# A change to a kernel

A Trainium2 kernel in raw Bass. Each change is traced through the code before it is run; then its result is given, and at the end why.

## The inputs

From the reference program:

~~~python
kernel_name = 'mk_cond_resid_d1_seqx_r2_4bcdfd'
_drawn_inputs = setup_inputs
def setup_inputs(seed: int=0):
    np.random.seed(seed)
    _w = jnp.asarray
    def _rec_inputs():
        import jax
        import jax.numpy as jnp
        _rk = jax.random.key(seed)
        x = 4.136e-05 + 0.9999 * jax.random.normal(jax.random.fold_in(_rk, 1), (32, 512, 512), jnp.float32)
        _lenS = 512 - jax.random.randint(jax.random.fold_in(_rk, 7), (32,), 0, max(1, 512 // 4) + 1, jnp.int32)
        _lenS2 = 512 - jax.random.randint(jax.random.fold_in(_rk, 8), (32,), 0, max(1, 512 // 4) + 1, jnp.int32)
        cond_1024 = -0.00608245 + 1.00131 * jax.random.normal(jax.random.fold_in(_rk, 11), (32, 512), jnp.float32)
        return (x, cond_1024)
    x, cond_1024 = _rec_inputs()
    def _L0_cond_setup():
        import jax, jax.numpy as jnp
        import numpy as np
        B, T, D_IN, V_IN, E = (64, 128, 512, 512, 512)
        key = jax.random.key(seed)
        ks = jax.random.split(key, 16)
        s = 0.01
        return {'video': jax.random.normal(ks[0], (B, V_IN), jnp.float32), 'seq': jax.random.normal(ks[1], (B, T, D_IN), jnp.float32), 'W_z': jax.random.normal(ks[2], (D_IN, E), jnp.float32) * s, 'U_z': jax.random.normal(ks[3], (E, E), jnp.float32) * s, 'C_z': jax.random.normal(ks[4], (V_IN, E), jnp.float32) * s, 'b_z': jnp.zeros((E,), jnp.float32), 'W_r': jax.random.normal(ks[5], (D_IN, E), jnp.float32) * s, 'U_r': jax.random.normal(ks[6], (E, E), jnp.float32) * s, 'C_r': jax.random.normal(ks[7], (V_IN, E), jnp.float32) * s, 'b_r': jnp.zeros((E,), jnp.float32), 'W': jax.random.normal(ks[8], (D_IN, E), jnp.float32) * s, 'U': jax.random.normal(ks[9], (E, E), jnp.float32) * s, 'C': jax.random.normal(ks[10], (V_IN, E), jnp.float32) * s, 'b': jnp.zeros((E,), jnp.float32)}
    _L0_cond_all = _L0_cond_setup()
    _L0_cond_in = {k: v for k, v in _L0_cond_all.items() if k in ('W_z', 'U_z', 'C_z', 'b_z', 'W_r', 'U_r', 'C_r', 'b_r', 'W', 'U', 'C', 'b')}
    del _L0_cond_all
    return {'x': x, 'cond_1024': cond_1024, 'L0_cond_W_z': _L0_cond_in['W_z'], 'L0_cond_U_z': _L0_cond_in['U_z'], 'L0_cond_C_z': _L0_cond_in['C_z'], 'L0_cond_b_z': _L0_cond_in['b_z'], 'L0_cond_W_r': _L0_cond_in['W_r'], 'L0_cond_U_r': _L0_cond_in['U_r'], 'L0_cond_C_r': _L0_cond_in['C_r'], 'L0_cond_b_r': _L0_cond_in['b_r'], 'L0_cond_W': _L0_cond_in['W'], 'L0_cond_U': _L0_cond_in['U'], 'L0_cond_C': _L0_cond_in['C'], 'L0_cond_b': _L0_cond_in['b']}
def setup_inputs(seed=0):
    import zlib
    import numpy as np
    out = dict(_drawn_inputs(seed))
    spreads = {'L0_cond_b_z': (0.0, 0.8), 'L0_cond_b_r': (0.0, 0.8), 'L0_cond_b': (0.0, 0.1)}
    factors = {'L0_cond_W_z': 3.823,
     'L0_cond_U_z': 8.0,
     'L0_cond_C_z': 4.656,
     'L0_cond_W_r': 8.0,
     'L0_cond_U_r': 8.0,
     'L0_cond_C_r': 8.0}
    for name, (base, spread) in spreads.items():
        noise = np.random.default_rng([zlib.crc32(name.encode()), seed]).standard_normal(out[name].shape)
        drawn = base * np.exp(spread * noise) if base else spread * noise
        out[name] = jnp.asarray(drawn.astype(out[name].dtype))
    for name, factor in factors.items():
        out[name] = (out[name] * factor).astype(out[name].dtype)
    return out
~~~

## The kernel

This version passes the check below.

~~~python
import concourse.bass as bass
from concourse import mybir
from contextlib import ExitStack
def conditioned_gru_residual_kernel(nc, x, cond, W_z, U_z, C_z, b_z, W_r, U_r, C_r, b_r, W_h, U_h, C_h, b_h, out):
    f32, f16 = mybir.dt.float32, mybir.dt.float16
    ALU, ACT = mybir.AluOpType, mybir.ActivationFunctionType
    B, T, D = x.shape
    E = U_z.shape[1]
    P = 128
    J = P // B
    Q = P // B
    N = E // J
    G = 3
    R, C, Z = 0, 1, 2
    RC = slice(R, C + 1)
    SET = 4
    BLOCK = 8
    BODY = 8
    BUFS = 2
    STEPS = BLOCK * BODY
    PASSES = T // STEPS
    SLOTS = 4
    MULS = 2 * Q * J
    BEFORE_C = 5
    X_TURN = 2
    assert D == E and J * N == E and Q * B == N and T % STEPS == 0
    x_rows = x.rearrange("b (n t) (j e) -> n j b t e", t=BLOCK, j=J)
    out_rows = out.rearrange("b (n t) (j e) -> n j b t e", t=BLOCK, j=J)
    ctx = ExitStack()
    with ctx:
        def sb(name, shape, dt=f32):
            return ctx.enter_context(nc.sbuf_tensor(name, shape, dt))
        def sem(name):
            return ctx.enter_context(nc.semaphore(name))
        def pair(name):
            return [sem(f"{name}{j}") for j in range(2)]
        u = sb("u", [P, G, Q, E])
        w = sb("w", [P, G, Q, E])
        c_w = sb("c_w", [P, G, Q, E])
        x_nat = [sb(f"x_nat{n}", [P, BLOCK, N]) for n in range(BUFS)]
        result = [sb(f"result{n}", [P, BLOCK, N]) for n in range(BUFS)]
        x_t = [sb(f"x_t{k}", [P, SET, N]) for k in range(2)]
        state = sb("state", [P, SLOTS, N])
        h_t = sb("h_t", [P, N])
        reset = sb("reset", [P, N])
        reset_t = sb("reset_t", [P, N])
        gate_r, gate_z, gate_c = sb("gate_r", [P, N]), sb("gate_z", [P, N]), sb("gate_c", [P, N])
        keep, kept, taken = sb("keep", [P, N]), sb("kept", [P, N]), sb("taken", [P, N])
        cond_nat = sb("cond_nat", [P, N])
        cond_t = sb("cond_t", [P, N])
        bias = sb("bias", [P, G, N])
        base = sb("base", [P, G, N])
        zeros = sb("zeros", [P, SET * N], f16)
        rc_bank = [[ctx.enter_context(nc.psum_tensor(f"rc_bank{k}{h}", [P, 2, 2, N], f32)) for h in range(2)]
                   for k in range(2)]
        z_bank = [ctx.enter_context(nc.psum_tensor(f"z_bank{k}", [P, SET, N], f32)) for k in range(2)]
        base_cell = [rc_bank[1][0][:, 0, 0], rc_bank[1][1][:, 0, 0], z_bank[1][:, 0]]
        def cell(k, g, c):
            return z_bank[k][:, c] if g == Z else rc_bank[k][c // 2][:, c % 2, g]
        s_state_zero, s_zeros = sem("s_state_zero"), sem("s_zeros")
        s_cond_in, s_bias_in = sem("s_cond_in"), sem("s_bias_in")
        s_c_in, s_w_in, s_u_in = ([sem(f"{n}{g}") for g in range(G)] for n in ("s_c_in", "s_w_in", "s_u_in"))
        s_cond_t, s_base_mm, s_base, s_bits = sem("s_cond_t"), sem("s_base_mm"), sem("s_base"), sem("s_bits")
        x_in, result_out = pair("x_in"), pair("result_out")
        x_t_ready = sem("x_t_ready")
        rc_seeded, z_seeded = sem("rc_seeded"), sem("z_seeded")
        r_mm, z_mm, c_mm = sem("r_mm"), sem("z_mm"), sem("c_mm")
        r_gate, z_keep, z_gate, c_gate = sem("r_gate"), sem("z_keep"), sem("z_gate"), sem("c_gate")
        reset_ready, reset_t_ready = sem("reset_ready"), sem("reset_t_ready")
        kept_ready, taken_ready = sem("kept_ready"), sem("taken_ready")
        h_ready, h_t_ready, out_ready = sem("h_ready"), sem("h_t_ready"), sem("out_ready")
        def part(j):
            return slice(B * j, B * (j + 1))
        def cols(c):
            return slice(N * c, N * (c + 1))
        block = ctx.enter_context(nc.Block())
        @block.sync
        def _(sp):
            def load_x(n, j):
                for p in range(J):
                    sp.dma_start(x_nat[j][part(p)], x_rows[n, p]).then_inc(x_in[j], 16)
            def load_weights(tile, source, done):
                rows = source.rearrange("(j q s) e -> j s q e", j=J, q=Q)
                for p in range(J):
                    sp.dma_start(tile[part(p)], rows[p]).then_inc(done, 16)
            for p in range(J):
                sp.dma_start(cond_nat[part(p)], cond[:, cols(p)]).then_inc(s_cond_in, 16)
            for g, b in enumerate((b_r, b_h, b_z)):
                for p in range(J):
                    sp.dma_start(bias[part(p), g], b[cols(p)].unsqueeze(0).to_broadcast([B, N])).then_inc(s_bias_in, 16)
            for n in range(BUFS):
                load_x(n, n)
            for g, c in enumerate((C_r, C_h, C_z)):
                load_weights(c_w[:, g], c, s_c_in[g])
            for g, m in enumerate((W_r, W_h, W_z)):
                load_weights(w[:, g], m, s_w_in[g])
            for g, m in enumerate((U_r, U_h, U_z)):
                load_weights(u[:, g], m, s_u_in[g])
            def block_of_steps(i, j, last):
                n = i * BODY + j
                sp.wait_ge(out_ready, BLOCK * (n + 1) if last else sp.snap(BLOCK * n + BLOCK))
                if not (last and j >= BODY - BUFS):
                    load_x(n + BUFS, j % BUFS)
                for p in range(J):
                    sp.dma_start(out_rows[n, p], result[j % BUFS][part(p)]).then_inc(result_out[j % BUFS], 16)
            with sp.Fori(0, PASSES - 1) as i:
                for j in range(BODY):
                    block_of_steps(i, j, False)
            for j in range(BODY):
                block_of_steps(PASSES - 1, j, True)
            for n in range(BUFS):
                sp.wait_ge(result_out[n], 16 * J * (T // BLOCK // BUFS))
        @block.gpsimd
        def _(pool):
            nc.gpsimd.memset(state[:], 0.0).then_inc(s_state_zero, 1)
            nc.gpsimd.memset(h_t[:], 0.0).then_inc(s_state_zero, 1)
            nc.gpsimd.memset(zeros[:], 0.0).then_inc(s_zeros, 1)
            pool.wait_ge(s_state_zero, 2)
            pool.sem_inc(h_t_ready, 1)
            def step(i, tt, first, last):
                s = i * STEPS + tt
                j, t = divmod(tt, BLOCK)
                now = s + 1 if first or last else pool.snap(s + 1)
                pool.wait_ge(z_keep, now)
                nc.gpsimd.tensor_tensor(kept[:], keep[:], state[:, (tt - 1) % SLOTS], ALU.mult).then_inc(kept_ready, 1)
                n = j % BUFS
                if t == 0 and (j >= BUFS or not first):
                    pool.wait_ge(result_out[n], 16 * J * (i * (BODY // BUFS) + j // BUFS))
                pool.wait_ge(h_ready, now)
                nc.gpsimd.tensor_tensor(result[n][:, t], x_nat[n][:, t], state[:, tt % SLOTS], ALU.add)\
                    .then_inc(out_ready, 1)
            for tt in range(STEPS):
                step(0, tt, True, False)
            with pool.Fori(1, PASSES - 1) as i:
                for tt in range(STEPS):
                    step(i, tt, False, False)
            for tt in range(STEPS):
                step(PASSES - 1, tt, False, True)
        @block.tensor
        def _(pe):
            def product(out, turned, weights, first=False):
                for q in range(Q):
                    for j in range(J):
                        last = nc.tensor.matmul(out[part(j)], turned[:, part(q)], weights[:, q, cols(j)],
                                                start=first and q == 0, stop=q == Q - 1, skip_group_check=True)
                return last
            def project(k, c, f0, f1, sets):
                for f in range(f0, f1):
                    q, j = divmod(f % (Q * J), J)
                    rc = f < Q * J
                    if q == 0 and j == 0 and c == 0:
                        pe.wait_ge(rc_seeded if rc else z_seeded, 2 * sets if rc else sets)
                        if rc:
                            pe.wait_ge(x_t_ready, sets)
                    turned = x_t[k][:, c, part(q)]
                    if rc:
                        nc.tensor.matmul(rc_bank[k][c // 2][part(j), c % 2], turned, w[:, RC, q, cols(j)],
                                         start=False, stop=True, skip_group_check=True)
                    else:
                        nc.tensor.matmul(z_bank[k][part(j), c], turned, w[:, Z, q, cols(j)],
                                         start=False, stop=True, skip_group_check=True)
            pe.wait_ge(s_cond_t, 1)
            for g in range(G):
                pe.wait_ge(s_c_in[g], 16 * J)
                product(base_cell[g], cond_t, c_w[:, g], first=True).then_inc(s_base_mm, 1)
            pe.wait_ge(s_zeros, 1)
            pe.wait_ge(s_base, G)
            for k in range(2):
                for bank in (*rc_bank[k], z_bank[k]):
                    nc.tensor.matmul(bank[:], zeros[:, 0:P], zeros[:], start=True, stop=True).then_inc(s_bits, 1)
            for g in range(G):
                pe.wait_ge(s_w_in[g], 16 * J)
            for c in range(SET):
                project(0, c, 0, MULS, 1)
            for g in range(G):
                pe.wait_ge(s_u_in[g], 16 * J)
            def step(i, tt, last):
                s = i * STEPS + tt
                k, c = divmod(tt, SET)
                here, there = k % 2, (k + 1) % 2
                now = s + 1 if last else pe.snap(s + 1)
                sets = (s - c) // SET + 2 if last else pe.snap(i * (STEPS // SET) + k + 2)
                fill = not (last and tt >= STEPS - SET)
                pe.wait_ge(h_t_ready, now)
                product(cell(here, R, c), h_t, u[:, R]).then_inc(r_mm, 1)
                product(cell(here, Z, c), h_t, u[:, Z]).then_inc(z_mm, 1)
                if fill:
                    project(there, c, 0, BEFORE_C, sets)
                pe.wait_ge(reset_t_ready, now)
                product(cell(here, C, c), reset_t, u[:, C]).then_inc(c_mm, 1)
                if fill:
                    project(there, c, BEFORE_C, MULS, sets)
            with pe.Fori(0, PASSES - 1) as i:
                for tt in range(STEPS):
                    step(i, tt, False)
            for tt in range(STEPS):
                step(PASSES - 1, tt, True)
        @block.scalar
        def _(act):
            def seed_rc(k, h):
                nc.scalar.activation(rc_bank[k][h][:], base[:, RC].unsqueeze(1).to_broadcast([P, 2, 2, N]), ACT.Copy)\
                    .then_inc(rc_seeded, 1)
            def seed_z(k):
                nc.scalar.activation(z_bank[k][:], base[:, Z].unsqueeze(1).to_broadcast([P, SET, N]), ACT.Copy)\
                    .then_inc(z_seeded, 1)
            act.wait_ge(s_bits, 2 * G)
            act.wait_ge(s_base, G)
            for k in range(2):
                seed_rc(k, 0)
                seed_rc(k, 1)
                seed_z(k)
            def step(i, tt, last):
                s = i * STEPS + tt
                k, c = divmod(tt, SET)
                here = k % 2
                reseed = not (last and tt >= STEPS - 2 * SET + c)
                now = s + 1 if last else act.snap(s + 1)
                act.wait_ge(r_mm, now)
                nc.scalar.activation(gate_r[:], cell(here, R, c), ACT.Sigmoid).then_inc(r_gate, 1)
                act.wait_ge(z_mm, now)
                nc.scalar.activation(keep[:], cell(here, Z, c), ACT.Sigmoid, scale=-1.0).then_inc(z_keep, 1)
                nc.scalar.activation(gate_z[:], cell(here, Z, c), ACT.Sigmoid).then_inc(z_gate, 1)
                if reseed and c == 2:
                    act.wait_ge(c_gate, s if last else act.snap(s))
                    seed_rc(here, 0)
                act.wait_ge(c_mm, now)
                nc.scalar.activation(gate_c[:], cell(here, C, c), ACT.Tanh).then_inc(c_gate, 1)
                if reseed and c == SET - 1:
                    act.wait_ge(z_gate, now)
                    seed_z(here)
                    act.wait_ge(c_gate, now)
                    seed_rc(here, 1)
            with act.Fori(0, PASSES - 1) as i:
                for tt in range(STEPS):
                    step(i, tt, False)
            for tt in range(STEPS):
                step(PASSES - 1, tt, True)
        @block.vector
        def _(dve):
            V = nc.vector
            dve.wait_ge(s_cond_in, 16 * J)
            V.transpose(cond_t[:], cond_nat[:]).then_inc(s_cond_t, 1)
            def turn_x(k, j, half):
                V.transpose(x_t[k][:].rearrange("p c n -> p (c n)"),
                            x_nat[j][:, half * SET:(half + 1) * SET].rearrange("p c n -> p (c n)"))\
                    .then_inc(x_t_ready, 1)
            dve.wait_ge(x_in[0], 16 * J)
            turn_x(0, 0, 0)
            turn_x(1, 0, 1)
            dve.wait_ge(s_bias_in, 16 * J * G)
            for g in range(G):
                dve.wait_ge(s_base_mm, g + 1)
                V.tensor_tensor(base[:, g], base_cell[g], bias[:, g], ALU.add).then_inc(s_base, 1)
            def step(i, tt, last):
                s = i * STEPS + tt
                k, c = divmod(tt, SET)
                now = s + 1 if last else dve.snap(s + 1)
                old, new = state[:, (tt - 1) % SLOTS], state[:, tt % SLOTS]
                dve.wait_ge(r_gate, now)
                V.tensor_tensor(reset[:], gate_r[:], old, ALU.mult).then_inc(reset_ready, 1)
                dve.wait_ge(reset_ready, now)
                V.transpose(reset_t[:], reset[:]).then_inc(reset_t_ready, 1)
                if c == X_TURN and not (last and tt >= STEPS - 2 * SET):
                    m = k + 2
                    n = m // 2
                    if m % 2 == 0:
                        dve.wait_ge(x_in[n % BUFS], 16 * J * (i * (BODY // BUFS) + n // BUFS + 1))
                    turn_x(m % 2, n % BUFS, m % 2)
                dve.wait_ge(c_gate, now)
                V.tensor_tensor(taken[:], gate_c[:], gate_z[:], ALU.mult).then_inc(taken_ready, 1)
                dve.wait_ge(kept_ready, now)
                dve.wait_ge(taken_ready, now)
                V.tensor_tensor(new, taken[:], kept[:], ALU.add).then_inc(h_ready, 1)
                dve.wait_ge(h_ready, now)
                V.transpose(h_t[:], new).then_inc(h_t_ready, 1)
            with dve.Fori(0, PASSES - 1) as i:
                for tt in range(STEPS):
                    step(i, tt, False)
            for tt in range(STEPS):
                step(PASSES - 1, tt, True)
_INS = ["x", "cond_1024", "L0_cond_W_z", "L0_cond_U_z", "L0_cond_C_z", "L0_cond_b_z", "L0_cond_W_r", "L0_cond_U_r",
        "L0_cond_C_r", "L0_cond_b_r", "L0_cond_W", "L0_cond_U", "L0_cond_C", "L0_cond_b"]
def kernel(**inputs):
    import numpy as _np
    import concourse.bacc as _bacc
    from concourse import mybir as _mybir
    from concourse.bass_utils import run_bass_kernel_spmd as _run
    nc = _bacc.Bacc("TRN2", target_bir_lowering=False, num_devices=1)
    arrays, args = {}, []
    for name in _INS:
        a = _np.ascontiguousarray(inputs[name])
        arrays[f"in_{name}_dram"] = a
        args.append(nc.dram_tensor(f"in_{name}_dram", a.shape, _mybir.dt.from_np(a.dtype), kind="ExternalInput").ap())
    shape = inputs["x"].shape
    args.append(nc.dram_tensor("out_dram", shape, _mybir.dt.float32, kind="ExternalOutput").ap())
    conditioned_gru_residual_kernel(nc, *args)
    r = _run(nc, [arrays], core_ids=[0])
    return r.results[0]["out_dram"]
~~~

## The check

Each version is built for the chip and then run in the instruction-level simulator with its race detector on. The run must end, and the outputs must be finite and agree with the reference within bounds. A version can fail by a data race, a semaphore race, a deadlock, NaN or inf, wrong values, a read of memory that it has not written, or a refusal by the build. The simulator fills memory that was never written with NaN and refuses most reads of bytes that still belong to an earlier tile.

## Change 1, to the kernel above

~~~diff
--- before.py
+++ after.py
@@ -20,6 +20,7 @@
     STEPS = BLOCK * BODY
     PASSES = T // STEPS
     SLOTS = 4
+    HALVES = 2
     MULS = 2 * Q * J
     BEFORE_C = 5
     X_TURN = 2
@@ -69,6 +70,8 @@
         reset_ready, reset_t_ready = sem("reset_ready"), sem("reset_t_ready")
         kept_ready, taken_ready = sem("kept_ready"), sem("taken_ready")
         h_ready, h_t_ready, out_ready = sem("h_ready"), sem("h_t_ready"), sem("out_ready")
+        def half(a):
+            return slice(N // HALVES * a, N // HALVES * (a + 1))
         def part(j):
             return slice(B * j, B * (j + 1))
         def cols(c):
@@ -116,7 +119,7 @@
             nc.gpsimd.memset(h_t[:], 0.0).then_inc(s_state_zero, 1)
             nc.gpsimd.memset(zeros[:], 0.0).then_inc(s_zeros, 1)
             pool.wait_ge(s_state_zero, 2)
-            pool.sem_inc(h_t_ready, 1)
+            pool.sem_inc(h_t_ready, HALVES)
             def step(i, tt, first, last):
                 s = i * STEPS + tt
                 j, t = divmod(tt, BLOCK)
@@ -126,7 +129,7 @@
                 n = j % BUFS
                 if t == 0 and (j >= BUFS or not first):
                     pool.wait_ge(result_out[n], 16 * J * (i * (BODY // BUFS) + j // BUFS))
-                pool.wait_ge(h_ready, now)
+                pool.wait_ge(h_ready, HALVES * (s + 1) if first or last else pool.snap(HALVES * s + HALVES))
                 nc.gpsimd.tensor_tensor(result[n][:, t], x_nat[n][:, t], state[:, tt % SLOTS], ALU.add)\
                     .then_inc(out_ready, 1)
             for tt in range(STEPS):
@@ -138,8 +141,10 @@
                 step(PASSES - 1, tt, False, True)
         @block.tensor
         def _(pe):
-            def product(out, turned, weights, first=False):
+            def product(out, turned, weights, first=False, halves=None):
                 for q in range(Q):
+                    if halves is not None and q % (Q // HALVES) == 0:
+                        pe.wait_ge(*halves[q * HALVES // Q])
                     for j in range(J):
                         last = nc.tensor.matmul(out[part(j)], turned[:, part(q)], weights[:, q, cols(j)],
                                                 start=first and q == 0, stop=q == Q - 1, skip_group_check=True)
@@ -181,13 +186,12 @@
                 now = s + 1 if last else pe.snap(s + 1)
                 sets = (s - c) // SET + 2 if last else pe.snap(i * (STEPS // SET) + k + 2)
                 fill = not (last and tt >= STEPS - SET)
-                pe.wait_ge(h_t_ready, now)
-                product(cell(here, R, c), h_t, u[:, R]).then_inc(r_mm, 1)
+                halves = [HALVES * s + (a + 1) if last else pe.snap(HALVES * s + (a + 1)) for a in range(HALVES)]
+                product(cell(here, R, c), h_t, u[:, R], halves=[(h_t_ready, a) for a in halves]).then_inc(r_mm, 1)
                 product(cell(here, Z, c), h_t, u[:, Z]).then_inc(z_mm, 1)
                 if fill:
                     project(there, c, 0, BEFORE_C, sets)
-                pe.wait_ge(reset_t_ready, now)
-                product(cell(here, C, c), reset_t, u[:, C]).then_inc(c_mm, 1)
+                product(cell(here, C, c), reset_t, u[:, C], halves=[(reset_t_ready, a) for a in halves]).then_inc(c_mm, 1)
                 if fill:
                     project(there, c, BEFORE_C, MULS, sets)
             with pe.Fori(0, PASSES - 1) as i:
@@ -257,22 +261,20 @@
                 now = s + 1 if last else dve.snap(s + 1)
                 old, new = state[:, (tt - 1) % SLOTS], state[:, tt % SLOTS]
                 dve.wait_ge(r_gate, now)
-                V.tensor_tensor(reset[:], gate_r[:], old, ALU.mult).then_inc(reset_ready, 1)
-                dve.wait_ge(reset_ready, now)
-                V.transpose(reset_t[:], reset[:]).then_inc(reset_t_ready, 1)
-                if c == X_TURN and not (last and tt >= STEPS - 2 * SET):
-                    m = k + 2
-                    n = m // 2
-                    if m % 2 == 0:
-                        dve.wait_ge(x_in[n % BUFS], 16 * J * (i * (BODY // BUFS) + n // BUFS + 1))
-                    turn_x(m % 2, n % BUFS, m % 2)
+                for a in range(HALVES):
+                    ready = (HALVES * s + (a + 1) if last else dve.snap(HALVES * s + (a + 1)))
+                    V.tensor_tensor(reset[:, half(a)], gate_r[:, half(a)], old[:, half(a)], ALU.mult).then_inc(reset_ready, 1)
+                    dve.wait_ge(reset_ready, ready)
+                    V.transpose(reset_t[:, half(a)], reset[:, half(a)]).then_inc(reset_t_ready, 1)
                 dve.wait_ge(c_gate, now)
                 V.tensor_tensor(taken[:], gate_c[:], gate_z[:], ALU.mult).then_inc(taken_ready, 1)
                 dve.wait_ge(kept_ready, now)
                 dve.wait_ge(taken_ready, now)
-                V.tensor_tensor(new, taken[:], kept[:], ALU.add).then_inc(h_ready, 1)
-                dve.wait_ge(h_ready, now)
-                V.transpose(h_t[:], new).then_inc(h_t_ready, 1)
+                for a in range(HALVES):
+                    ready = (HALVES * s + (a + 1) if last else dve.snap(HALVES * s + (a + 1)))
+                    V.tensor_tensor(new[:, half(a)], taken[:, half(a)], kept[:, half(a)], ALU.add).then_inc(h_ready, 1)
+                    dve.wait_ge(h_ready, ready)
+                    V.transpose(h_t[:, half(a)], new[:, half(a)]).then_inc(h_t_ready, 1)
             with dve.Fori(0, PASSES - 1) as i:
                 for tt in range(STEPS):
                     step(i, tt, False)
~~~

### Trace

1. Hunks in order.
 - `HALVES = 2` is added.
 - `half(a)` gives `slice(N // HALVES * a, ...)`.
 - Pool: the initial `sem_inc(h_t_ready, 1)` becomes `HALVES`, and the `h_ready` wait becomes `HALVES * (s + 1)`.
 - Tensor: `product` gains `halves`, a wait in front of q = 0 and q = 2. The R and C products lose their single waits on `h_t_ready` and `reset_t_ready` and take half waits.
 - Vector: `reset`/`reset_t` and `new`/`h_t` are written by halves. The `if c == X_TURN ...` block, with its `x_in` wait and its `turn_x` call, is deleted.

2. Constants. B = 32 and E = 512, so J = Q = 4 and N = 128. STEPS = 64, PASSES = 8, MULS = 32. `half(0)` is columns 0..63 and `half(1)` is 64..127. The vector transpose works on 32x32 blocks, as the Trainium skill's Vector engine page states, so a [128, 64] slice holds whole blocks. Block (i, j) stays inside block-column-local positions, because the code already used each 32-column group of `h_t` as `turned[:, part(q)]`. Columns 0..63 of the source therefore yield columns 0..63 of the result. The shapes are legal.

3. `h_t_ready` values. Pool adds 2. Step 0 on the tensor engine waits for 1 before q = 0 and for 2 before q = 2. Vector adds two per step, so the total is 4 after step 0. Step 1 waits for 3 and 4. In the last pass s = 511 waits for 1023 and 1024, and the count after step 510 is 2 + 2*511 = 1024. `halves[q * HALVES // Q]` is index 0 at q = 0 and index 1 at q = 2. q = 0, 1 read columns 0..63 and q = 2, 3 read 64..127, which matches the halves.

4. `reset_t_ready` starts at 0. Step s adds its increments 2s+1 and 2s+2, the two values waited for. The vector engine's own waits on `reset_ready` and `h_ready` use the same 2s+1 and 2s+2, both counters starting at 0. Pool waits for `h_ready` at 2s+2, which covers both halves of the state slot.

5. Can pool's initial increment and a vector increment both satisfy one wait on `h_t_ready`? The first vector increment comes after `c_gate` of step 0, which follows `c_mm`, which follows both step-0 waits on the tensor engine. The orders are separated, so no semaphore race shows here.

6. Can the half writes of `h_t` overtake readers? At step s, vector writes `h_t[:, half(0)]` after `wait_ge(c_gate, now)`. That gate follows `c_mm`, and the matmuls of R and Z that read `h_t` precede the C product on the tensor engine. The Trainium skill says matmuls start and complete in program order. The new write waits for all readers.

7. Can `reset_t` be overwritten early? Its step s+1 write follows `r_gate`, hence `r_mm` of s+1, issued after the C product of s. For `kept`, pool's next write follows its `h_ready` wait at 2s+2, after both vector additions have read it. For `gate_r`, the scalar rewrite follows `r_mm`, whose product waited for both halves of `h_t`. These are ordered.

8. The deleted block, taken by its effects. Its call made one `x_t_ready` increment at each step with c = 2 until near the end. What increments remain? Only `turn_x(0, 0, 0)` and `turn_x(1, 0, 1)` in front of the bias wait, so the counter ends at 2. No other line increments `x_t_ready`.

9. The waiter is in `project`: `pe.wait_ge(x_t_ready, sets)`, executed when q = j = c = 0 and f is below 16.
 - Preamble: `project(0, c, 0, MULS, 1)` waits for 1, satisfied.
 - tt = 0: `sets` = 0 + 0 + 2 = 2. `fill` is true, f = 0 is within `0, BEFORE_C`, and the wait for 2 is satisfied.
 - tt = 1..3: c is nonzero, no wait.
 - tt = 4: k = 1, c = 0, `sets` = 0*16 + 1 + 2 = 3. The wait needs 3 and the counter stays at 2.

10. Does the tensor engine get as far as tt = 4? Steps 0..3 need gates from scalar, `kept` from pool and the halves from vector, all matched above. For tt = 4, `h_t_ready` must reach 10: 2 + 2*4 = 10. The R and Z products are issued. Then `rc_seeded` must reach 2 * 3 = 6: four seeds in the preamble, a fifth at step 2 by `seed_rc(here, 0)` and a sixth at step 3 by `seed_rc(here, 1)`. That wait is met. The next one, `x_t_ready` at 3, is not.

11. What follows the stall? The C product of step 4 is never issued, so `c_mm` stays at 4. Scalar completes `gate_r`, `keep` and `gate_z` of step 4, then waits for `c_mm` at 5. Vector finishes both halves of `reset_t` and waits for `c_gate` at 5. Pool finishes `kept` and waits for `h_ready` at 10, which stays at 8. Sync waits for `out_ready` at 8 while it is 4. All five engines are blocked in the first pass.

12. Could another fault be met earlier? Through tt = 4, `x_t` is only read after its two startup writes, and x_nat is not reloaded because sync is held at `out_ready` 8. So the stale x that the deletion would also cause, and any race between a reload and a transpose, is never reached. The bank reseeds at steps 2 and 3 wait on the same scalar and tensor counters as before, and the seeded halves are not touched by the diff. Steps 3 to 7 show no race in the half waits. The extra snapped values resemble the existing ones; the printed lines give no ground for a refusal.

13. Weighing. The half-splitting is consistent by count. The missing `turn_x` is certain on every schedule: the tensor engine waits for the third `x_t_ready` increment, which no line makes. The forecast is a stop in step 4 of the first pass, before any wrong value can be compared.

Verdict before the run: it deadlocks (chance of passing: 2 in 100).

### Result

The version deadlocked.

~~~text
DeadlockException: Deadlock detected!
simulate(): machine quiescent with 54 timeline(s) still parked — deadlock:
  core 0 I-13243: parked on SemWait { wait: SyncWait { sync_type: semaphore, id: 126, ant_name: Some("c_mm"), wait_mode: sem_ge_reg, wait_value: None, wait_reg: Some("Activation_tmp_13235") }, receive_overhead_ns: 8 }
  core 0 I-14536: parked on SemWait { wait: SyncWait { sync_type: semaphore, id: 130, ant_name: Some("c_gate"), wait_mode: sem_ge_reg, wait_value: None, wait_reg: Some("DVE_tmp_14520") }, receive_overhead_ns: 7 }
  core 0 I-17127: parked on SemWait { wait: SyncWait { sync_type: semaphore, id: 137, ant_name: Some("out_ready"), wait_mode: sem_ge_reg, wait_value: None, wait_reg: Some("SP_tmp_121") }, receive_overhead_ns: 0 }
  core 0 I-2304: parked on SemWait { wait: SyncWait { sync_type: semaphore, id: 121, ant_name: Some("x_t_ready"), wait_mode: sem_ge_reg, wait_value: None, wait_reg: Some("PE_tmp_2298") }, receive_overhead_ns: 29 }
[cut]
~~~

## Trying a fix

Steps 8 to 11 found this fault: the shown waits on `x_t_ready`, `c_mm`, `c_gate` and `out_ready` match the tensor, scalar, vector and sync engines there. The repair restores the deleted `turn_x` block with its `x_in` wait, behind the half loop of `reset_t`.

~~~diff
--- before.py
+++ after.py
@@ -267,4 +267,10 @@
                     dve.wait_ge(reset_ready, ready)
                     V.transpose(reset_t[:, half(a)], reset[:, half(a)]).then_inc(reset_t_ready, 1)
+                if c == X_TURN and not (last and tt >= STEPS - 2 * SET):
+                    m = k + 2
+                    n = m // 2
+                    if m % 2 == 0:
+                        dve.wait_ge(x_in[n % BUFS], 16 * J * (i * (BODY // BUFS) + n // BUFS + 1))
+                    turn_x(m % 2, n % BUFS, m % 2)
                 dve.wait_ge(c_gate, now)
                 V.tensor_tensor(taken[:], gate_c[:], gate_z[:], ALU.mult).then_inc(taken_ready, 1)
~~~

Step 2 now raises `x_t_ready` to 3 before step 4 asks for it, and each later set gets its turn likewise. The block stands once per step, outside the half loop, so it does not count double. Inside `turn_x` the parameter `half` hides the new function harmlessly. The remaining risk is a race in the half waits that the stop concealed over later steps and the loop's passes; their counts and orders appear sound. Chance of passing: 93 in 100.

The patched version passed the check.

The pass confirms that the half waits and the restored block hold together in the simulator; the patched version was not run on a chip. The patch cures the fault, because the turned x arrives with its count. It takes back only the deletion and keeps every half wait. By the code, the block could also stand behind the `h_t` half loop of the same step; that place was not run.

## Why change 1 failed

The deciding rule comes from the code: a `wait_ge` ends only if enough increments are issued. Before the change, each step with c = 2 turned set k + 2, up to the guard, so the increment came two steps before the step in which the tensor engine waits for it.

By the code, a chip would hang too, since no engine adds the missing increment; not run there. The Trainium skill's page on debugging hangs lists unsatisfiable semaphore waits as a usual cause.

The trace in hindsight. The trace's verdict was right. Steps 8 and 9 decided it, and step 10 showed that the tensor engine gets that far. For step 11, pool's wait is not in the printed part of the message. The patched version keeps every half wait, and its pass settles for the simulator the doubts of steps 3 to 7 and 12 on counts, races and the build. Step 12's stale x was never reached in the failing version; the patched version restores the turns.

To carry over. When an edit rewrites a loop body and drops a block, list the increments and waits that go with it, then compare each semaphore's remaining increments with the first wait that exceeds them.
